# A change to a kernel

A Trainium2 kernel in raw Bass. Each change is traced through the code before it is run; then its result is given, and at the end why.

## The inputs

From the reference program:

~~~python
kernel_name = 'mk_xattn_seq_d1_seqx_r2_4e2fd5'
_drawn_inputs = setup_inputs
def setup_inputs(seed: int=0):
    np.random.seed(seed)
    _w = jnp.asarray
    def _rec_inputs():
        import jax
        import jax.numpy as jnp
        _rk = jax.random.key(seed)
        x = 7.22e-05 + 1 * jax.random.normal(jax.random.fold_in(_rk, 1), (32, 512, 512), jnp.float32)
        _lenS = 512 - jax.random.randint(jax.random.fold_in(_rk, 7), (32,), 0, max(1, 512 // 4) + 1, jnp.int32)
        _lenS2 = 512 - jax.random.randint(jax.random.fold_in(_rk, 8), (32,), 0, max(1, 512 // 4) + 1, jnp.int32)
        _ctx_1024P = jax.random.normal(jax.random.fold_in(_rk, 11), (32, 16, 512), jnp.float32)
        _ctx_1024c = jax.random.dirichlet(jax.random.fold_in(_rk, 511), 0.3 * jnp.ones((16,), jnp.float32), (32, 512))
        _ctx_1024t = jnp.einsum('bsk,bkd->bsd', _ctx_1024c, _ctx_1024P)
        _ctx_1024t = _ctx_1024t * jax.lax.rsqrt(jnp.mean(jnp.square(_ctx_1024t)) + 1e-12) * 0.953939
        ctx_1024 = 4.13588e-05 + 0.999923 * (_ctx_1024t + 0.3 * jax.random.normal(jax.random.fold_in(_rk, 611), (32, 512, 512), jnp.float32))
        return (x, ctx_1024)
    x, ctx_1024 = _rec_inputs()
    def _L0_xattn_setup():
        import jax, jax.numpy as jnp
        import numpy as np
        NH = 16
        key = jax.random.key(seed)
        ks = jax.random.split(key, 5)
        B, N, D = (4, 1024, 512)
        return {'tgt': jax.random.normal(ks[0], (B, N, D), dtype=jnp.float32), 'memory': jax.random.normal(ks[1], (B, N, D), dtype=jnp.float32), 'Wq': jax.random.normal(ks[2], (D, D), dtype=jnp.float32) * (1.0 / np.sqrt(D)), 'Wk': jax.random.normal(ks[3], (D, D), dtype=jnp.float32) * (1.0 / np.sqrt(D)), 'Wv': jax.random.normal(ks[4], (D, D), dtype=jnp.float32) * (1.0 / np.sqrt(D))}
    _L0_xattn_all = _L0_xattn_setup()
    _L0_xattn_in = {k: v for k, v in _L0_xattn_all.items() if k in ('Wq', 'Wk', 'Wv')}
    del _L0_xattn_all
    return {'x': x, 'ctx_1024': ctx_1024, 'L0_xattn_Wq': _L0_xattn_in['Wq'], 'L0_xattn_Wk': _L0_xattn_in['Wk'], 'L0_xattn_Wv': _L0_xattn_in['Wv']}
def setup_inputs(seed=0):
    import zlib
    import numpy as np
    out = dict(_drawn_inputs(seed))
    spreads = {}
    factors = {}
    for name, (base, spread) in spreads.items():
        noise = np.random.default_rng([zlib.crc32(name.encode()), seed]).standard_normal(out[name].shape)
        drawn = base * np.exp(spread * noise) if base else spread * noise
        out[name] = jnp.asarray(drawn.astype(out[name].dtype))
    for name, factor in factors.items():
        out[name] = (out[name] * factor).astype(out[name].dtype)
    return out
~~~

## The kernel

This version passes the check below.

~~~python
from contextlib import ExitStack
import concourse.bass as bass
from concourse import mybir
F32 = mybir.dt.float32
F32R = mybir.dt.float32r
ALU = mybir.AluOpType
ACT = mybir.ActivationFunctionType
AX_X = mybir.AxisListType.X
P = 128
HEADS = 16
DK = 32
HPG = P // DK
BPG = 4
def cross_attention_add(nc, x, ctx, wq, wk, wv, out):
    B, N, D = x.shape
    T = N // P
    C = D // P
    HG = HEADS // HPG
    G = B // BPG
    RING = G - 1
    HALF = D // 2
    HALF_HEADS, HALF_GROUPS, HALF_TILES = HEADS // 2, HG // 2, HALF // P
    AHEAD = 3
    MAX_AHEAD = 2
    S_BANKS = AHEAD + 1
    PT_SLOTS = HPG + 2
    Q_SLOTS = 2 * HPG
    SCALE = float(DK) ** -0.5
    HI, LO = 0, 1
    PASSES = ((HI, HI), (HI, LO), (LO, HI))
    DVE_GROUPS = (0, 2, 4, 6)
    POOL_GROUPS = (1, 3, 5, 7)
    assert T == 4 and C == 4 and HG == 4 and N == 512 and D == HEADS * DK
    x_rows = x.rearrange("b (j p) d -> p j b d", p=P)
    out_rows = out.rearrange("b (j p) d -> p j b d", p=P)
    with ExitStack() as stack:
        def sb(name, shape, dtype=F32, where=stack):
            return where.enter_context(nc.sbuf_tensor(name, shape, dtype))
        def sem(name):
            return stack.enter_context(nc.semaphore(name))
        x_first = sb("x_first", [P, T, BPG, D])
        RAW_KQ, RAW_V_WQ_T, WK_T, X0_T, WV_T, CTX_T = range(RING, RING + 6)
        CTX_RAW = RING - 1
        with ExitStack() as early:
            sb("slots_before_wk_t", [P, WK_T, BPG, D], where=early)
            wk_t = sb("wk_t", [P, 2, C, HALF], F32R, where=early)
            sb("slots_before_wv_t", [P, WV_T - X0_T, BPG, D], where=early)
            wv_t = sb("wv_t", [P, 2, C, HALF], F32R, where=early)
            ctx_t = sb("ctx_t", [P, 2, C, N], F32R, where=early)
        ring = sb("ring", [P, 2 * RING, BPG, D])
        ctx_raw = ring[:, CTX_RAW, :, :]
        wk_raw, wq_raw = ring[:, RAW_KQ, 0:HALF_TILES, :], ring[:, RAW_KQ, HALF_TILES:, :]
        wv_raw = ring[:, RAW_V_WQ_T, 0:HALF_TILES, :]
        wq_t = ring[:, RAW_V_WQ_T, HALF_TILES:, :].rearrange("p a (c n) -> p (a c) n", n=HALF)
        x0_t = ring[:, X0_T, :, :]
        ident = sb("ident", [P, P])
        q_t = sb("q_t", [P, HG, N])
        q_diag = sb("q_diag", [P, 2, Q_SLOTS, P], F32R)
        k_t = sb("k_t", [P, 2, HG, N], F32R)
        v = sb("v", [P, T, D])
        probs = sb("probs", [P, 2, N])
        probs_t = sb("probs_t", [P, PT_SLOTS, T, P])
        att_t = sb("att_t", [P, HG, P])
        att = sb("att", [P, D])
        neg_max = sb("neg_max", [P, HEADS])
        row_sum = sb("row_sum", [P, HEADS])
        recip = sb("recip", [P, HEADS])
        bank = stack.enter_context(nc.psum_tensor("bank", [P, 8, 512], F32))
        PT_BANK, ATT_T_BANK, ATT_BANK = S_BANKS, S_BANKS + 2, S_BANKS + 3
        att_t_ps = bank[:, ATT_T_BANK, :].rearrange("p (g n) -> p g n", g=HG)
        att_ps = bank[:, ATT_BANK, :]
        ctx_loaded, wk_loaded, x0_loaded, wq_loaded, wv_loaded = (
            sem(n) for n in ("ctx_loaded", "wk_loaded", "x0_loaded", "wq_loaded", "wv_loaded"))
        loaded = [sem(f"loaded{g}") for g in range(G)]
        added = [sem(f"added{g}") for g in range(G)]
        stored = [sem(f"stored{g}") for g in range(G)]
        ident_ready, q_zeroed = sem("ident_ready"), sem("q_zeroed")
        bank_filled, dve_evacuated, act_evacuated = sem("bank_filled"), sem("dve_evacuated"), sem("act_evacuated")
        q_hi_ready, q_lo_ready = sem("q_hi_ready"), sem("q_lo_ready")
        scores_ready, max_ready, exp_ready = sem("scores_ready"), sem("max_ready"), sem("exp_ready")
        transposed, probs_t_ready = sem("transposed"), sem("probs_t_ready")
        att_t_summed, att_t_ready = sem("att_t_summed"), sem("att_t_ready")
        att_back, recip_ready, att_ready, att_ps_ready = (
            sem("att_back"), sem("recip_ready"), sem("att_ready"), sem("att_ps_ready"))
        jobs = []
        def job(kind, i, half, how):
            jobs.append((kind, i, half, how))
        phase_end = {}
        for half in range(2):
            for i in range(HALF_TILES):
                job("wq_t", i, half, ("dve", "act")[i % 2])
            phase_end["wq_t", half] = len(jobs)
            if half == 0:
                for c in range(C):
                    job("x0_t", c, 0, ("dve", "act")[c % 2])
            for i in range(HALF_GROUPS):
                job("queries", i, half, "act")
            phase_end["queries", half] = len(jobs)
            if half == 0:
                for c in range(C):
                    job("ctx_t", c, 0, "split")
                phase_end["ctx_t", 0] = len(jobs)
            for i in range(HALF_TILES):
                job("wk_t", i, half, "split")
            phase_end["wk_t", half] = len(jobs)
            for i in range(HALF_GROUPS):
                job("keys", i, half, "split")
            phase_end["keys", half] = len(jobs)
            for i in range(HALF_TILES):
                job("wv_t", i, half, "split")
            phase_end["wv_t", half] = len(jobs)
            for i in range(T // 2):
                job("values", i, half, "dve")
            phase_end["values", half] = len(jobs)
        first_half = range(0, phase_end["values", 0])
        job_bank = []
        for n, (kind, i, half, _) in enumerate(jobs):
            if half == 0:
                job_bank.append(PT_BANK + (n - phase_end["keys", 0]) if n >= phase_end["keys", 0] else n % 8)
            elif n < phase_end["keys", 1]:
                job_bank.append((n - first_half.stop) % ATT_T_BANK)
            else:
                job_bank.append(S_BANKS - 1 + (n - phase_end["keys", 1]) % 3)
        by_act = [how in ("split", "act") for *_, how in jobs]
        by_dve = [how in ("split", "dve") for *_, how in jobs]
        def emptied(eng, n):
            eng.wait_ge(act_evacuated, sum(by_act[:n]))
            eng.wait_ge(dve_evacuated, sum(by_dve[:n]))
        def job_dest(n):
            kind, i, half, _ = jobs[n]
            ps = bank[:, job_bank[n], :]
            two = ps.rearrange("p (a n) -> p a n", a=2)
            if kind == "ctx_t":
                return [ctx_t[:, part, i, :] for part in (HI, LO)], ps
            if kind in ("wk_t", "wv_t"):
                w = wk_t if kind == "wk_t" else wv_t
                return [w[:, part, 2 * i:2 * i + 2, :] for part in (HI, LO)], two
            if kind == "keys":
                return [k_t[:, part, half * HALF_GROUPS + i, :] for part in (HI, LO)], ps
            if kind == "x0_t":
                return [x0_t[:, i, :]], ps
            if kind == "wq_t":
                return [wq_t[:, 2 * i:2 * i + 2, :]], two
            if kind == "queries":
                return [q_t[:, half * HALF_GROUPS + i, :]], ps
            return [v[:, 2 * i:2 * i + 2, half * HALF:(half + 1) * HALF]], two
        def unit(j, half=1):
            return j + half
        def unit_cols(j, half):
            return slice(half * HALF, (half + 1) * HALF) if isinstance(j, int) and j == 0 else slice(0, D)
        def x_slot(j, g, cols=slice(0, D)):
            if g == 0:
                return x_first[:, j, :, cols]
            return ring[:, (j % 2) * RING + (g - 1), :, cols]
        def laid_out_at(first, last_head, more):
            return [h for h in range(HPG // 2, HEADS, HPG)
                    if first <= h < last_head and (h + Q_SLOTS < HEADS and first == 0 and last_head == HEADS
                                                   or h + Q_SLOTS >= HEADS and more)]
        block = stack.enter_context(nc.Block())
        @block.sync
        def _(sp):
            def load(j, g):
                if g == 0:
                    sp.dma_start(x_first[:, j, 1:BPG, :], x_rows[:, j, 1:BPG, :]).then_inc(loaded[0], 16)
                else:
                    sp.dma_start(x_slot(j, g), x_rows[:, j, g * BPG:(g + 1) * BPG, :]).then_inc(loaded[g], 16)
            def load_weights(half, w, to, loads):
                rows = w[half * HALF:(half + 1) * HALF, :]
                sp.dma_start(to, rows.rearrange("(t p) d -> p t d", p=P)).then_inc(loads, 16)
            def store(j, g, half=1):
                sp.wait_ge(added[g], unit(j, half) + 1)
                cols = unit_cols(j, half)
                sp.dma_start(out_rows[:, j, g * BPG:(g + 1) * BPG, cols], x_slot(j, g, cols)).then_inc(stored[g], 16)
            def reload(j, g):
                sp.wait_ge(stored[g], (unit(j) + 1) * 16)
                sp.wait_ge(loaded[g], (j + 2) * 16)
                load(j + 2, g)
            load_weights(0, wq, wq_raw, wq_loaded)
            sp.dma_start(x_first[:, :, 0, :], x_rows[:, :, 0, :]).then_inc(x0_loaded, 16)
            sp.dma_start(ctx_raw, ctx[0].rearrange("(t p) d -> p t d", p=P)).then_inc(ctx_loaded, 16)
            load_weights(0, wk, wk_raw, wk_loaded)
            load_weights(0, wv, wv_raw, wv_loaded)
            load(0, 0)
            for g in range(1, G):
                if g - 1 == CTX_RAW:
                    sp.wait_ge(bank_filled, phase_end["ctx_t", 0])
                load(0, g)
            sp.wait_ge(bank_filled, phase_end["wv_t", 0])
            load_weights(1, wq, wq_raw, wq_loaded)
            load_weights(1, wk, wk_raw, wk_loaded)
            load_weights(1, wv, wv_raw, wv_loaded)
            for j in range(1, T):
                sp.wait_ge(loaded[0], j * 16)
                load(j, 0)
            for g in range(G):
                store(0, g, 0)
            held_until = {RAW_KQ: phase_end["wk_t", 1], RAW_V_WQ_T: phase_end["wv_t", 1], WK_T: phase_end["keys", 1],
                          X0_T: phase_end["queries", 1]}
            for g in range(1, G):
                sp.wait_ge(bank_filled, held_until.get(RING + g - 1, len(jobs)))
                sp.wait_ge(loaded[g], 16)
                load(1, g)
            LAG = 2
            for j in range(2):
                for g in range(G):
                    store(j, g)
                    if g - LAG >= 1:
                        reload(j, g - LAG)
                for g in range(G - LAG, G):
                    reload(j, g)
            with sp.Fori(2, T) as j:
                for g in range(G):
                    store(j, g)
            for g in range(G):
                sp.wait_ge(stored[g], (unit(T - 1) + 1) * 16)
        @block.gpsimd
        def _(pool):
            nc.gpsimd.memset(ident[:, :], 0.0).then_inc(ident_ready, 1)
            pool.wait_ge(ident_ready, 1)
            nc.gpsimd.affine_select(out=ident[:, :], in_=ident[:, :], compare_op=ALU.not_equal, fill=1.0, base=0,
                                    pattern=[[-1, P]], channel_multiplier=1).then_inc(ident_ready, 1)
            nc.gpsimd.memset(q_diag[:, :, :, :].bitcast(F32), 0.0).then_inc(q_zeroed, 1)
            def add_unit(j, half=1):
                cols = unit_cols(j, half)
                pool.wait_ge(att_ready, unit(j, half) + 1)
                for g in POOL_GROUPS:
                    pool.wait_ge(loaded[g], (j + 1) * 16)
                    xs = x_slot(j, g, cols)
                    a = att[:, cols]
                    nc.gpsimd.tensor_tensor(xs, xs, a.unsqueeze(1).to_broadcast([P, BPG, a.shape[1]]),
                                            ALU.add).then_inc(added[g], 1)
            add_unit(0, 0)
            add_unit(0, 1)
            with pool.Fori(1, T) as j:
                add_unit(j)
        @block.tensor
        def _(pe):
            mm = nc.tensor.matmul
            inputs = {("ctx_t", 0): ctx_loaded, ("wk_t", 0): wk_loaded, ("x0_t", 0): x0_loaded, ("wq_t", 0): wq_loaded,
                      ("wv_t", 0): wv_loaded}
            used = {}
            def project(n):
                kind, i, half, _ = jobs[n]
                ps = bank[:, job_bank[n], :]
                if (kind, i) in inputs:
                    pe.wait_ge(inputs[kind, i], 16 * (half + 1))
                if i == 0 and kind in ("keys", "queries", "values"):
                    emptied(pe, n)
                elif job_bank[n] in used:
                    emptied(pe, used[job_bank[n]] + 1)
                used[job_bank[n]] = n
                if kind in ("ctx_t", "x0_t"):
                    raw = ctx_raw if kind == "ctx_t" else x_first[:, :, 0, :]
                    for t in range(T):
                        last = nc.tensor.transpose(ps[:, t * P:(t + 1) * P], raw[:, t, i * P:(i + 1) * P], ident[:, :])
                elif kind in ("wk_t", "wq_t", "wv_t"):
                    raw = {"wk_t": wk_raw, "wq_t": wq_raw, "wv_t": wv_raw}[kind]
                    for m in range(2 * HALF_TILES):
                        c, t = 2 * i + m // HALF_TILES, m % HALF_TILES
                        last = nc.tensor.transpose(ps[:, m * P:(m + 1) * P], raw[:, t, c * P:(c + 1) * P], ident[:, :])
                elif kind == "keys":
                    for c in range(C):
                        for a, b in PASSES:
                            last = mm(ps, wk_t[:, a, c, i * P:(i + 1) * P], ctx_t[:, b, c, :],
                                      start=(c == 0 and (a, b) == PASSES[0]), stop=(c == C - 1 and (a, b) == PASSES[-1]))
                elif kind == "queries":
                    for c in range(C):
                        last = mm(ps, wq_t[:, c, i * P:(i + 1) * P], x0_t[:, c, :], start=(c == 0), stop=(c == C - 1))
                else:
                    for m in range(2):
                        t = 2 * i + m
                        for c in range(C):
                            for a, b in PASSES:
                                last = mm(ps[:, m * HALF:(m + 1) * HALF], ctx_t[:, a, c, t * P:(t + 1) * P], wv_t[:, b, c, :],
                                          start=(c == 0 and (a, b) == PASSES[0]), stop=(c == C - 1 and (a, b) == PASSES[-1]))
                last.then_inc(bank_filled, 1)
            def scores(j, h):
                g = h // HPG
                if h % HPG == 0:
                    pe.wait_ge(q_lo_ready, j * HG + g + 1)
                for a, b in PASSES:
                    last = mm(bank[:, h % S_BANKS, :], q_diag[:, a, h % Q_SLOTS, :], k_t[:, b, g, :],
                              start=((a, b) == PASSES[0]), stop=((a, b) == PASSES[-1]))
                last.then_inc(scores_ready, 1)
            def weigh_values(j, g):
                pe.wait_ge(probs_t_ready, j * HEADS + (g + 1) * HPG)
                if not (isinstance(j, int) and j == 0 and g == 0):
                    pe.wait_ge(att_t_ready, j * HG + g)
                for t in range(T):
                    for i in range(HPG):
                        h = g * HPG + i
                        last = mm(att_t_ps[i * DK:(i + 1) * DK, g, :], v[:, t, h * DK:(h + 1) * DK],
                                  probs_t[:, h % PT_SLOTS, t, :], start=(t == 0), stop=(t == T - 1),
                                  tile_position=(0, i * DK))
                last.then_inc(att_t_summed, 1)
            def turn_back(j, groups, half=1):
                pe.wait_ge(att_t_ready, j * HG + groups.stop)
                if not (isinstance(j, int) and unit(j, half) == 0):
                    pe.wait_ge(added[DVE_GROUPS[-1]], unit(j, half))
                for g in groups:
                    last = nc.tensor.transpose(att_ps[:, g * P:(g + 1) * P], att_t[:, g, :], ident[:, :])
                last.then_inc(att_back, 1)
            def heads(j, first, last_head, more):
                for h in range(first, last_head):
                    pe.wait_ge(exp_ready, j * HEADS + h + 1)
                    for t in range(T):
                        last = nc.tensor.transpose(bank[:, PT_BANK + h % 2, t * P:(t + 1) * P],
                                                   probs[:, h % 2, t * P:(t + 1) * P], ident[:, :])
                    last.then_inc(transposed, 1)
                    if h + AHEAD < last_head:
                        scores(j, h + AHEAD)
                    elif more:
                        scores(j + 1, h + AHEAD - HEADS)
                    if h % HPG == 1 and h - HPG >= first:
                        weigh_values(j, h // HPG - 1)
                weigh_values(j, last_head // HPG - 1)
            pe.wait_ge(ident_ready, 2)
            for half in range(2):
                start = first_half.stop * half
                for n in range(start, phase_end["wv_t", half]):
                    project(n)
                    if half == 1 and n + 1 == phase_end["wq_t", 1]:
                        turn_back(0, range(0, HALF_GROUPS), 0)
                for h in range(AHEAD):
                    used.pop(h, None)
                emptied(pe, phase_end["keys", half])
                for h in range(AHEAD):
                    scores(0, half * HALF_HEADS + h)
                for n in range(phase_end["wv_t", half], phase_end["values", half]):
                    project(n)
                emptied(pe, phase_end["values", half])
                used.clear()
                heads(0, half * HALF_HEADS, (half + 1) * HALF_HEADS, half == 1)
            turn_back(0, range(HALF_GROUPS, HG), 1)
            with pe.Fori(1, T - 1) as j:
                heads(j, 0, HEADS, True)
                turn_back(j, range(HG))
            heads(T - 1, 0, HEADS, False)
            turn_back(T - 1, range(HG))
        @block.scalar
        def _(act):
            def empty(n):
                if by_act[n]:
                    act.wait_ge(bank_filled, n + 1)
                    to, ps = job_dest(n)
                    if jobs[n][0] == "queries":
                        nc.scalar.mul(to[0], ps, SCALE).then_inc(act_evacuated, 1)
                    else:
                        nc.scalar.copy(to[HI], ps).then_inc(act_evacuated, 1)
            def query_high(j, g):
                for i in range(HPG):
                    rows = slice(i * DK, (i + 1) * DK)
                    last = nc.scalar.copy(q_diag[rows, HI, (g * HPG + i) % Q_SLOTS, :], q_t[rows, g, bass.ds(j * P, P)])
                last.then_inc(q_hi_ready, 1)
            def copy_transposed(j, h):
                act.wait_ge(transposed, j * HEADS + h + 1)
                nc.scalar.copy(probs_t[:, h % PT_SLOTS, :, :],
                               bank[:, PT_BANK + h % 2, :].rearrange("p (t n) -> p t n", t=T)).then_inc(probs_t_ready, 1)
            def heads(j, first, last_head, more):
                for h in range(first, last_head):
                    act.wait_ge(max_ready, j * HEADS + h + 1)
                    nc.scalar.activation(probs[:, h % 2, :], bank[:, h % S_BANKS, :], ACT.Exp, bias=neg_max[:, h:h + 1],
                                         scale=1.0, accum_out=row_sum[:, h:h + 1]).then_inc(exp_ready, 1)
                    if h > first:
                        copy_transposed(j, h - 1)
                    if h in laid_out_at(first, last_head, more):
                        g = (h + Q_SLOTS) // HPG
                        act.wait_ge(scores_ready, j * HEADS + (g - 1) * HPG)
                        query_high(j + g // HG, g % HG)
                copy_transposed(j, last_head - 1)
            for half in range(2):
                start = first_half.stop * half
                for n in range(start, phase_end["wk_t", half]):
                    empty(n)
                if half == 0:
                    act.wait_ge(q_zeroed, 1)
                act.wait_ge(act_evacuated, sum(by_act[:phase_end["queries", half]]))
                for g in range(half * HALF_GROUPS, (half + 1) * HALF_GROUPS):
                    query_high(0, g)
                for n in range(phase_end["wk_t", half], phase_end["values", half]):
                    empty(n)
                heads(0, half * HALF_HEADS, (half + 1) * HALF_HEADS, half == 1)
            with act.Fori(1, T - 1) as j:
                heads(j, 0, HEADS, True)
            heads(T - 1, 0, HEADS, False)
        @block.vector
        def _(dve):
            def empty(n):
                if by_dve[n]:
                    to, ps = job_dest(n)
                    if jobs[n][3] == "split":
                        dve.wait_ge(act_evacuated, sum(by_act[:n + 1]))
                        nc.vector.tensor_tensor(to[LO], ps, to[HI].bitcast(F32), ALU.subtract).then_inc(dve_evacuated, 1)
                    else:
                        dve.wait_ge(bank_filled, n + 1)
                        nc.vector.tensor_copy(to[0], ps).then_inc(dve_evacuated, 1)
            def query_low(j, g):
                dve.wait_ge(q_hi_ready, j * HG + g + 1)
                for i in range(HPG):
                    rows, slot = slice(i * DK, (i + 1) * DK), (g * HPG + i) % Q_SLOTS
                    last = nc.vector.tensor_tensor(q_diag[rows, LO, slot, :], q_t[rows, g, j * P:(j + 1) * P],
                                                   q_diag[rows, HI, slot, :].bitcast(F32), ALU.subtract)
                last.then_inc(q_lo_ready, 1)
            def head_max(j, h):
                dve.wait_ge(scores_ready, j * HEADS + h + 1)
                nc.vector.tensor_reduce(neg_max[:, h:h + 1], bank[:, h % S_BANKS, :], AX_X, ALU.max,
                                        negate=True).then_inc(max_ready, 1)
            def invert_sums(j, g):
                dve.wait_ge(exp_ready, j * HEADS + (g + 1) * HPG)
                cols = slice(g * HPG, (g + 1) * HPG)
                nc.vector.reciprocal(recip[:, cols], row_sum[:, cols]).then_inc(recip_ready, 1)
            def copy_att_t(j, g):
                dve.wait_ge(att_t_summed, j * HG + g + 1)
                nc.vector.tensor_copy(att_t[:, g, :], att_t_ps[:, g, :]).then_inc(att_t_ready, 1)
            def normalize(j, half=1):
                cols = unit_cols(j, half)
                hs = slice(cols.start // DK, cols.stop // DK)
                dve.wait_ge(att_back, unit(j, half) + 1)
                dve.wait_ge(recip_ready, j * HG + hs.stop // HPG)
                if unit(j, half) > 0:
                    dve.wait_ge(added[POOL_GROUPS[-1]], unit(j, half))
                back = att_ps[:, cols].rearrange("p (h d) -> p h d", d=DK)
                inverse = recip[:, hs].unsqueeze(2).to_broadcast([P, hs.stop - hs.start, DK])
                nc.vector.tensor_tensor(att[:, cols].rearrange("p (h d) -> p h d", d=DK), back, inverse,
                                        ALU.mult).then_inc(att_ready, 1)
                nc.vector.tensor_tensor(back, back, inverse, ALU.mult).then_inc(att_ps_ready, 1)
            def add(j, g, half=1):
                cols = unit_cols(j, half)
                dve.wait_ge(att_ps_ready, unit(j, half) + 1)
                dve.wait_ge(loaded[g], (j + 1) * 16)
                xs = x_slot(j, g, cols)
                a = att_ps[:, cols]
                nc.vector.tensor_tensor(xs, xs, a.unsqueeze(1).to_broadcast([P, BPG, a.shape[1]]),
                                        ALU.add).then_inc(added[g], 1)
            def heads(j, first, last_head, more, adds):
                adds = list(adds)
                for h in range(first + MAX_AHEAD, last_head):
                    head_max(j, h)
                    if h % HPG == 2 and h - HPG >= first:
                        invert_sums(j, h // HPG - 1)
                    if h % HPG == 0 and h - 2 * HPG >= first:
                        copy_att_t(j, h // HPG - 2)
                    if h - AHEAD in laid_out_at(first, last_head, more):
                        g = (h - AHEAD + Q_SLOTS) // HPG
                        query_low(j + g // HG, g % HG)
                    if adds and h % 3 == 0:
                        add(*adds.pop(0))
                while adds:
                    add(*adds.pop(0))
                g = last_head // HPG - 1
                invert_sums(j, g)
                copy_att_t(j, g - 1)
                if more:
                    for h in range(MAX_AHEAD):
                        head_max(j + 1, h)
                    query_low(j + 1, HALF_GROUPS - 1)
                copy_att_t(j, g)
            for half in range(2):
                start = first_half.stop * half
                adds = [] if half == 0 else [(0, g, 0) for g in DVE_GROUPS]
                for n in range(start, phase_end["wk_t", half]):
                    empty(n)
                    if half == 1 and n + 1 == phase_end["wq_t", 1]:
                        normalize(0, 0)
                    if adds and n >= phase_end["wq_t", 1]:
                        add(*adds.pop(0))
                for g in range(half * HALF_GROUPS, (half + 1) * HALF_GROUPS):
                    query_low(0, g)
                for n in range(phase_end["wk_t", half], phase_end["wv_t", half]):
                    empty(n)
                for h in range(MAX_AHEAD):
                    head_max(0, half * HALF_HEADS + h)
                for n in range(phase_end["wv_t", half], phase_end["values", half]):
                    empty(n)
                heads(0, half * HALF_HEADS, (half + 1) * HALF_HEADS, half == 1, adds)
            normalize(0, 1)
            for j in range(1, T):
                heads(j, 0, HEADS, j + 1 < T, [(j - 1, g) for g in DVE_GROUPS])
                normalize(j)
            for g in DVE_GROUPS:
                add(T - 1, g)
_INS = ["x", "ctx_1024", "L0_xattn_Wq", "L0_xattn_Wk", "L0_xattn_Wv"]
def kernel(**inputs):
    import numpy as _np
    import concourse.bacc as _bacc
    from concourse import mybir as _mybir
    from concourse.bass_utils import run_bass_kernel_spmd as _run
    nc = _bacc.Bacc("TRN2", target_bir_lowering=False, num_devices=1)
    arrays, args = {}, []
    for name in _INS:
        a = _np.ascontiguousarray(inputs[name])
        arrays[f"in_{name}_dram"] = a
        args.append(nc.dram_tensor(f"in_{name}_dram", a.shape, _mybir.dt.from_np(a.dtype), kind="ExternalInput").ap())
    shape = arrays["in_x_dram"].shape
    out = nc.dram_tensor("out_0_dram", shape, _mybir.dt.float32, kind="ExternalOutput").ap()
    cross_attention_add(nc, *args, out)
    r = _run(nc, [arrays], core_ids=[0])
    return r.results[0]["out_0_dram"]
~~~

## The check

Each version is built for the chip and then run in the instruction-level simulator with its race detector on. The run must end, and the outputs must be finite and agree with the reference within bounds. A version can fail by a data race, a semaphore race, a deadlock, NaN or inf, wrong values, a read of memory that it has not written, or a refusal by the build. The simulator fills memory that was never written with NaN and refuses most reads of bytes that still belong to an earlier tile. The race detector takes semaphore waits and drains, with what follows from them, as order. Queue order serves between TensorE's matmuls and transposes, except in the row-tile case below; on another engine it does not order a compute instruction's write after an earlier compute instruction's read, whatever the distance. It also counts as data races, when nothing orders them, two engines on one PSUM bank and 32-partition quadrant, reads included; two matmuls from different row tiles of one tiling mode into one bank and quadrant; and two Pool instructions in which different Q7 cores both read or both write the same 16 partitions, the cores being counted from each operand's start partition. A wait on an engine's compute instruction covers its earlier compute instructions. Most reads of SBUF or PSUM bytes last written under another tensor's name are refused, padding included.

## Change 1, to the kernel above

~~~diff
--- before.py
+++ after.py
@@ -71,7 +71,8 @@
         att_ps = bank[:, ATT_BANK, :]
         ctx_loaded, wk_loaded, x0_loaded, wq_loaded, wv_loaded = (
             sem(n) for n in ("ctx_loaded", "wk_loaded", "x0_loaded", "wq_loaded", "wv_loaded"))
-        loaded = [sem(f"loaded{g}") for g in range(G)]
+        first_loaded = [sem(f"first_loaded{j}") for j in range(T)]
+        loaded = [None] + [sem(f"loaded{g}") for g in range(1, G)]
         added = [sem(f"added{g}") for g in range(G)]
         stored = [sem(f"stored{g}") for g in range(G)]
         ident_ready, q_zeroed = sem("ident_ready"), sem("q_zeroed")
@@ -82,45 +83,31 @@
         att_t_summed, att_t_ready = sem("att_t_summed"), sem("att_t_ready")
         att_back, recip_ready, att_ready, att_ps_ready = (
             sem("att_back"), sem("recip_ready"), sem("att_ready"), sem("att_ps_ready"))
-        jobs = []
-        def job(kind, i, half, how):
-            jobs.append((kind, i, half, how))
-        phase_end = {}
+        STEPS = (
+            ["wq_t"] * HALF_TILES + ["x0_t"] * C + ["ctx_t"] * C + ["queries"] + ["wk_t"] * HALF_TILES
+            + ["queries", "lay out queries", "keys"] + ["wv_t"] * HALF_TILES + ["first scores", "keys"]
+            + ["values"] * (T // 2),
+            ["wq_t"] * HALF_TILES + ["wk_t"] * HALF_TILES + ["finish first half", "add", "queries", "add"]
+            + ["wv_t"] * HALF_TILES + ["queries", "lay out queries", "add", "keys", "first scores", "keys", "add"]
+            + ["values"] * (T // 2))
+        BANKS = ([0, 1] + [2, 3, 4, 5] + [6, 7, 0, 1] + [2] + [3, 4] + [5, 6] + [7, 4] + [5] + [6, 7],
+                 [0, 1] + [2, 3] + [4] + [5, 0] + [1, 3] + [4] + [5, 3])
+        EVACUATION = {"ctx_t": ["split"], "wk_t": ["split"], "wv_t": ["split"], "keys": ["split"], "x0_t": ["dve", "act"],
+                      "wq_t": ["dve", "act"], "queries": ["act"], "values": ["dve"]}
+        jobs, job_bank, steps, last_job = [], [], [], {}
         for half in range(2):
-            for i in range(HALF_TILES):
-                job("wq_t", i, half, ("dve", "act")[i % 2])
-            phase_end["wq_t", half] = len(jobs)
-            if half == 0:
-                for c in range(C):
-                    job("x0_t", c, 0, ("dve", "act")[c % 2])
-            for i in range(HALF_GROUPS):
-                job("queries", i, half, "act")
-            phase_end["queries", half] = len(jobs)
-            if half == 0:
-                for c in range(C):
-                    job("ctx_t", c, 0, "split")
-                phase_end["ctx_t", 0] = len(jobs)
-            for i in range(HALF_TILES):
-                job("wk_t", i, half, "split")
-            phase_end["wk_t", half] = len(jobs)
-            for i in range(HALF_GROUPS):
-                job("keys", i, half, "split")
-            phase_end["keys", half] = len(jobs)
-            for i in range(HALF_TILES):
-                job("wv_t", i, half, "split")
-            phase_end["wv_t", half] = len(jobs)
-            for i in range(T // 2):
-                job("values", i, half, "dve")
-            phase_end["values", half] = len(jobs)
-        first_half = range(0, phase_end["values", 0])
-        job_bank = []
-        for n, (kind, i, half, _) in enumerate(jobs):
-            if half == 0:
-                job_bank.append(PT_BANK + (n - phase_end["keys", 0]) if n >= phase_end["keys", 0] else n % 8)
-            elif n < phase_end["keys", 1]:
-                job_bank.append((n - first_half.stop) % ATT_T_BANK)
-            else:
-                job_bank.append(S_BANKS - 1 + (n - phase_end["keys", 1]) % 3)
+            banks, count = iter(BANKS[half]), {}
+            for what in STEPS[half]:
+                if what in EVACUATION:
+                    i = count[what] = count.get(what, -1) + 1
+                    steps.append((half, len(jobs)))
+                    jobs.append((what, i, half, EVACUATION[what][i % len(EVACUATION[what])]))
+                    job_bank.append(next(banks))
+                    last_job[what, half] = len(jobs)
+                else:
+                    steps.append((half, what))
+        last_job["ctx_t", 1], last_job["x0_t", 1] = last_job["ctx_t", 0], last_job["x0_t", 0]
+        NEEDS = {"keys": ("ctx_t", "wk_t"), "queries": ("x0_t", "wq_t"), "values": ("ctx_t", "wv_t")}
         by_act = [how in ("split", "act") for *_, how in jobs]
         by_dve = [how in ("split", "dve") for *_, how in jobs]
         def emptied(eng, n):
@@ -161,7 +148,7 @@
         def _(sp):
             def load(j, g):
                 if g == 0:
-                    sp.dma_start(x_first[:, j, 1:BPG, :], x_rows[:, j, 1:BPG, :]).then_inc(loaded[0], 16)
+                    sp.dma_start(x_first[:, j, 1:BPG, :], x_rows[:, j, 1:BPG, :]).then_inc(first_loaded[j], 16)
                 else:
                     sp.dma_start(x_slot(j, g), x_rows[:, j, g * BPG:(g + 1) * BPG, :]).then_inc(loaded[g], 16)
             def load_weights(half, w, to, loads):
@@ -183,19 +170,18 @@
             load(0, 0)
             for g in range(1, G):
                 if g - 1 == CTX_RAW:
-                    sp.wait_ge(bank_filled, phase_end["ctx_t", 0])
+                    sp.wait_ge(bank_filled, last_job["ctx_t", 0])
                 load(0, g)
-            sp.wait_ge(bank_filled, phase_end["wv_t", 0])
+            for j in range(1, T):
+                load(j, 0)
+            sp.wait_ge(bank_filled, last_job["wv_t", 0])
             load_weights(1, wq, wq_raw, wq_loaded)
             load_weights(1, wk, wk_raw, wk_loaded)
             load_weights(1, wv, wv_raw, wv_loaded)
-            for j in range(1, T):
-                sp.wait_ge(loaded[0], j * 16)
-                load(j, 0)
             for g in range(G):
                 store(0, g, 0)
-            held_until = {RAW_KQ: phase_end["wk_t", 1], RAW_V_WQ_T: phase_end["wv_t", 1], WK_T: phase_end["keys", 1],
-                          X0_T: phase_end["queries", 1]}
+            held_until = {RAW_KQ: last_job["wk_t", 1], RAW_V_WQ_T: last_job["queries", 1], WK_T: last_job["keys", 1],
+                          X0_T: last_job["queries", 1]}
             for g in range(1, G):
                 sp.wait_ge(bank_filled, held_until.get(RING + g - 1, len(jobs)))
                 sp.wait_ge(loaded[g], 16)
@@ -244,11 +230,10 @@
                 ps = bank[:, job_bank[n], :]
                 if (kind, i) in inputs:
                     pe.wait_ge(inputs[kind, i], 16 * (half + 1))
-                if i == 0 and kind in ("keys", "queries", "values"):
-                    emptied(pe, n)
-                elif job_bank[n] in used:
-                    emptied(pe, used[job_bank[n]] + 1)
-                used[job_bank[n]] = n
+                before = max([used.get(job_bank[n], 0)] + [last_job[k, half] for k in NEEDS.get(kind, ())])
+                if before:
+                    emptied(pe, before)
+                used[job_bank[n]] = n + 1
                 if kind in ("ctx_t", "x0_t"):
                     raw = ctx_raw if kind == "ctx_t" else x_first[:, :, 0, :]
                     for t in range(T):
@@ -315,22 +300,19 @@
                         weigh_values(j, h // HPG - 1)
                 weigh_values(j, last_head // HPG - 1)
             pe.wait_ge(ident_ready, 2)
-            for half in range(2):
-                start = first_half.stop * half
-                for n in range(start, phase_end["wv_t", half]):
-                    project(n)
-                    if half == 1 and n + 1 == phase_end["wq_t", 1]:
-                        turn_back(0, range(0, HALF_GROUPS), 0)
-                for h in range(AHEAD):
-                    used.pop(h, None)
-                emptied(pe, phase_end["keys", half])
-                for h in range(AHEAD):
-                    scores(0, half * HALF_HEADS + h)
-                for n in range(phase_end["wv_t", half], phase_end["values", half]):
-                    project(n)
-                emptied(pe, phase_end["values", half])
-                used.clear()
-                heads(0, half * HALF_HEADS, (half + 1) * HALF_HEADS, half == 1)
+            for half, what in steps:
+                if what == "finish first half":
+                    turn_back(0, range(0, HALF_GROUPS), 0)
+                elif what == "first scores":
+                    emptied(pe, last_job["keys", half] - 1)
+                    for h in range(AHEAD):
+                        scores(0, half * HALF_HEADS + h)
+                elif isinstance(what, int):
+                    project(what)
+                    if what + 1 == last_job["values", half]:
+                        emptied(pe, what + 1)
+                        used.clear()
+                        heads(0, half * HALF_HEADS, (half + 1) * HALF_HEADS, half == 1)
             turn_back(0, range(HALF_GROUPS, HG), 1)
             with pe.Fori(1, T - 1) as j:
                 heads(j, 0, HEADS, True)
@@ -368,18 +350,17 @@
                         act.wait_ge(scores_ready, j * HEADS + (g - 1) * HPG)
                         query_high(j + g // HG, g % HG)
                 copy_transposed(j, last_head - 1)
-            for half in range(2):
-                start = first_half.stop * half
-                for n in range(start, phase_end["wk_t", half]):
-                    empty(n)
-                if half == 0:
-                    act.wait_ge(q_zeroed, 1)
-                act.wait_ge(act_evacuated, sum(by_act[:phase_end["queries", half]]))
-                for g in range(half * HALF_GROUPS, (half + 1) * HALF_GROUPS):
-                    query_high(0, g)
-                for n in range(phase_end["wk_t", half], phase_end["values", half]):
-                    empty(n)
-                heads(0, half * HALF_HEADS, (half + 1) * HALF_HEADS, half == 1)
+            for half, what in steps:
+                if what == "lay out queries":
+                    if half == 0:
+                        act.wait_ge(q_zeroed, 1)
+                    act.wait_ge(act_evacuated, sum(by_act[:last_job["queries", half]]))
+                    for g in range(half * HALF_GROUPS, (half + 1) * HALF_GROUPS):
+                        query_high(0, g)
+                elif isinstance(what, int):
+                    empty(what)
+                    if what + 1 == last_job["values", half]:
+                        heads(0, half * HALF_HEADS, (half + 1) * HALF_HEADS, half == 1)
             with act.Fori(1, T - 1) as j:
                 heads(j, 0, HEADS, True)
             heads(T - 1, 0, HEADS, False)
@@ -427,7 +408,10 @@
             def add(j, g, half=1):
                 cols = unit_cols(j, half)
                 dve.wait_ge(att_ps_ready, unit(j, half) + 1)
-                dve.wait_ge(loaded[g], (j + 1) * 16)
+                if g == 0:
+                    dve.wait_ge(first_loaded[j], 16)
+                else:
+                    dve.wait_ge(loaded[g], (j + 1) * 16)
                 xs = x_slot(j, g, cols)
                 a = att_ps[:, cols]
                 nc.vector.tensor_tensor(xs, xs, a.unsqueeze(1).to_broadcast([P, BPG, a.shape[1]]),
@@ -455,24 +439,22 @@
                         head_max(j + 1, h)
                     query_low(j + 1, HALF_GROUPS - 1)
                 copy_att_t(j, g)
-            for half in range(2):
-                start = first_half.stop * half
-                adds = [] if half == 0 else [(0, g, 0) for g in DVE_GROUPS]
-                for n in range(start, phase_end["wk_t", half]):
-                    empty(n)
-                    if half == 1 and n + 1 == phase_end["wq_t", 1]:
-                        normalize(0, 0)
-                    if adds and n >= phase_end["wq_t", 1]:
-                        add(*adds.pop(0))
-                for g in range(half * HALF_GROUPS, (half + 1) * HALF_GROUPS):
-                    query_low(0, g)
-                for n in range(phase_end["wk_t", half], phase_end["wv_t", half]):
-                    empty(n)
-                for h in range(MAX_AHEAD):
-                    head_max(0, half * HALF_HEADS + h)
-                for n in range(phase_end["wv_t", half], phase_end["values", half]):
-                    empty(n)
-                heads(0, half * HALF_HEADS, (half + 1) * HALF_HEADS, half == 1, adds)
+            adds = [(0, g, 0) for g in DVE_GROUPS]
+            for half, what in steps:
+                if what == "finish first half":
+                    normalize(0, 0)
+                elif what == "add":
+                    add(*adds.pop(0))
+                elif what == "lay out queries":
+                    for g in range(half * HALF_GROUPS, (half + 1) * HALF_GROUPS):
+                        query_low(0, g)
+                elif what == "first scores":
+                    for h in range(MAX_AHEAD):
+                        head_max(0, half * HALF_HEADS + h)
+                elif isinstance(what, int):
+                    empty(what)
+                    if what + 1 == last_job["values", half]:
+                        heads(0, half * HALF_HEADS, (half + 1) * HALF_HEADS, half == 1, adds)
             normalize(0, 1)
             for j in range(1, T):
                 heads(j, 0, HEADS, j + 1 < T, [(j - 1, g) for g in DVE_GROUPS])
~~~

### Trace

1. The hunks in order.
   - Semaphores: `loaded[0]` becomes `None`, and `first_loaded[j]` gives one semaphore to each of the four `x_first` loads.
   - Jobs: `phase_end` and computed banks give way to `STEPS`, `BANKS`, `last_job` and `NEEDS`.
   - SP: loads of `x_first` for j=1..3 move earlier and lose their waits; `held_until` uses `last_job`, and slot `RAW_V_WQ_T` now waits on `queries`.
   - PE `project`: the wait becomes `before = max(...)`, and `used` holds n+1.
   - PE, ACT, DVE: the half loops become a walk over `steps`.
   - DVE `add`: group 0 waits on `first_loaded[j]`.
   - DVE main: `adds` is built once, "add" steps pop it, and `heads(..., adds)` is called from the walk.

2. Job numbers.
   - Half 0: wq_t 0,1; x0_t 2-5; ctx_t 6-9; queries 10; wk_t 11,12; queries 13; keys 14; wv_t 15,16; keys 17; values 18,19. `BANKS[0]` has 2+4+4+1+2+2+2+1+2 = 20 entries.
   - Half 1: wq_t 20,21; wk_t 22,23; queries 24; wv_t 25,26; queries 27; keys 28,29; values 30,31. `BANKS[1]` has 12 entries.
   - Both counts match, so `next(banks)` never runs dry.

3. Semaphores of the `x_first` loads. Does anything still index `loaded[0]`? `load` branches on g == 0, `reload` is called with g ≥ 1, the j=1 loop starts at g=1, and `POOL_GROUPS` are odd. DVE `add` branches. Each `first_loaded[j]` gets one DMA of 16 and a wait for 16, so no partial counts of two DMAs mix. The moved loads write `x_first[:, j, 1:BPG, :]`, disjoint from the batch-0 rows that the x0_t transposes read. No fault there.

4. Are half 0's banks emptied before reuse? Job 8 takes bank 0, with `used[0]` = 1. Job 10 takes bank 2: max(3, x0_t 6, wq_t 2) = 6. Job 14 takes bank 6: max(7, 10, 13) = 13, so `wk_t` and `ctx_t` are written. Job 16 takes bank 4 with 13; job 17 bank 5 with 14. Job 18 takes bank 6: max(15, 10, 17) = 17, which covers `wv_t`. Job 19 takes bank 7 with 17. The first scores use banks 0, 1, 2 after `emptied(pe, 17)`, which covers jobs 8, 9, 10 there and key group 0 of job 14. Heads 0-2 all have g=0, so job 17 is not needed yet. `emptied(pe, 20)` precedes `heads`, whose score 3 enters bank 3 and whose transposes enter banks 4 and 5.

5. Half 1 after `used.clear()`. The last `weigh_values` of half 0 waits for `probs_t_ready` 8, an ACT copy later than all eight exps; each exp waited on `max_ready`. Thus banks 0-5 have no pending reader. Job 26 takes bank 0 with 21; 27 takes bank 1 with 22; 28 takes bank 3 with 24; 29 takes bank 4 with 25; 30 takes bank 5 with 27; 31 takes bank 3 with 29. First scores wait with 29, covering jobs 26, 27 and 22 in banks 0, 1, 2. Every bank closes by these numbers.

6. Raw and ring slots. SP reloads raw weights after `bank_filled` 17, hence after jobs 0,1, 11,12 and 15,16 have read them. Slot 8 holds `wv_raw` and `wq_t`; `last_job["queries", 1]` = 28 exceeds 27 for wv_t. Slot 7 waits for 24, slot 9 for 30, slot 10 for 28, the others for 32. All last readers are covered.

7. Query layout. ACT waits for the `act_evacuated` count of jobs up to 13 (half 0) or 27 (half 1) before `query_high`, and q_zeroed in half 0. In half 1 slots 0-7 are rewritten after ACT has seen `bank_filled` 21, past all of half 0's scores on PE. DVE's `query_low` follows `q_hi_ready`. Ordered.

8. The DVE walk in half 0. Before, the list was `adds = [] if half == 0 else [(0, g, 0) for g in DVE_GROUPS]`. Now `adds = [(0, g, 0) for g in DVE_GROUPS]` stands ahead of the walk with no test on half. Which steps pop it before half 0's `heads`? `STEPS[0]` has no "add". So at job 19 (`what + 1 == last_job["values", 0]` = 20) the call is `heads(0, 0, 8, False, adds)` with four entries: groups 0, 2, 4, 6.

9. Inside that call, `adds = list(adds)` copies the four. The loop runs h = 2..7. At h=2 there is `head_max(0, 2)` and 2 % 3 is not 0. At h=3, `head_max(0, 3)` runs, then `if adds and h % 3 == 0: add(*adds.pop(0))` gives `add(0, 0, 0)`. That emits `dve.wait_ge(att_ps_ready, unit(j, half) + 1)`, with unit(0, 0) = 0, so a wait for 1.

10. Who raises `att_ps_ready`? Its only increment is the second multiply in `normalize`, a DVE instruction. The first `normalize(0, 0)` is emitted at "finish first half", in `STEPS[1]` after job 23, behind this wait on the same queue. The Trainium skill says the VectorE queue is strict FIFO, so nothing later can pass the wait. DVE stands at value 0 for ever.

11. The others follow. ACT's exp of head 4 needs `max_ready` 5, while DVE has given 4 (heads 0-3). PE waits on `exp_ready` for head 4, SP on `added[0]` and Pool on `att_ready`. No other engine supplies the missing increment.

12. Does half 1 have a comparable trouble? Its steps contain four "add", so the outer list would be empty at its `heads`; the group-6 add would precede `turn_back(0, range(2, 4), 1)`. That part is consistent, though never reached.

13. Weighing. Banks, slots, loads and layout order all close, and no new operand form appears for any engine. The DVE wait at h=3 of half 0 needs an increment from later on its own queue, and this holds on every schedule. The forecast is a deadlock in the first half of row tile 0, before any output is stored.

Verdict before the run: it deadlocks (chance of passing: 2 in 100).

### Result

The version deadlocked.

~~~text
DeadlockException: Deadlock detected!
simulate(): machine quiescent with 54 timeline(s) still parked — deadlock:
  core 0 I-1436: parked on SemWait { wait: SyncWait { sync_type: semaphore, id: 140, ant_name: Some("max_ready"), wait_mode: sem_ge_imm, wait_value: Some(5), wait_reg: None }, receive_overhead_ns: 8 }
  core 0 I-1872: parked on SemWait { wait: SyncWait { sync_type: semaphore, id: 149, ant_name: Some("att_ps_ready"), wait_mode: sem_ge_imm, wait_value: Some(1), wait_reg: None }, receive_overhead_ns: 11 }
  core 0 I-322: parked on SemWait { wait: SyncWait { sync_type: semaphore, id: 148, ant_name: Some("att_ready"), wait_mode: sem_ge_imm, wait_value: Some(1), wait_reg: None }, receive_overhead_ns: 8 }
[cut]
~~~

## Trying a fix

Steps 8 to 10 of the trace found it: DVE's wait for `att_ps_ready` at 1 comes from `add(0, 0, 0)` in half 0's `heads`. The waits for `max_ready` at 5 and `att_ready` at 1 follow. Half 0 must receive an empty list, as before the change.

~~~diff
--- before.py
+++ after.py
@@ -455,5 +455,5 @@
                     empty(what)
                     if what + 1 == last_job["values", half]:
-                        heads(0, half * HALF_HEADS, (half + 1) * HALF_HEADS, half == 1, adds)
+                        heads(0, half * HALF_HEADS, (half + 1) * HALF_HEADS, half == 1, adds if half == 1 else [])
             normalize(0, 1)
             for j in range(1, T):
~~~

Half 0's `heads` now emits no add, so DVE reaches `normalize(0, 0)` after jobs 20 to 23. The four "add" steps still pop groups 0, 2, 4 and 6 once each, and the last precedes the `turn_back` that needs `added[6]` at 1. The remaining risk is a fault in half 1 that the deadlock hid. Banks, slot releases and evacuation counts recounted from `STEPS` and `BANKS` close, so that risk looks small. Chance of passing: 92 in 100.

The patched version passed the check.

The pass confirms that the deadlock is gone and that no fault behind it shows in the simulator; the patched version was not run on a chip. The patch cures the fault: half 0's `heads` receives an empty list again, no wait is added, and no overlap or part of the change is given up. Building `adds` at "finish first half", with an empty list before the walk, would serve too.

## Why change 1 failed

A wait cannot be met by an instruction that stands later on its own queue when no other engine raises the semaphore. This rests on the code's only increment of that semaphore and on the Trainium skill's PSUM page, which calls the VectorE queue strict FIFO. Before the change, `adds = [] if half == 0 else ...` kept every add behind the first `normalize`. A chip would hang too, though that is not run.

The trace in hindsight. The forecast of a deadlock was right. Steps 8 to 10 decided it and hold, and the message agrees with step 11's `max_ready` 5. The jobs (20 and 12), the banks and the `emptied` counts, recounted, agree with the code. The patched version's pass bears out, for the simulator only, the new bank order, the early `x_first` loads, the slot waits and step 12's reading of half 1; none of these was tested alone.

To carry over. When per-half loops are merged into one walk over a step list, check every list that used to be chosen by half at each call that consumes it, and ask of each wait it then emits whether the awaited increments come earlier on that queue or from another engine that can reach them.
